# A change to a kernel

A Trainium2 kernel in Tile. Each change is traced through the code before it is run; then its result is given, and at the end why.

## The inputs

From the reference program:

~~~python
kernel_name = 'mk_perceiver_d4_seqx_r4_ac1f24'
~~~

The reference program's inputs, by name, type and shape:

~~~text
x: float32 [16, 64, 256]
ctx_768: float32 [16, 1024, 192]
mask_BxS2_bk0: bool [16, 1024]
L0_xattn_Wq: float32 [256, 256]
L0_xattn_Wk: float32 [256, 192]
L0_xattn_Wv: float32 [256, 192]
L0_xattn_Wo: float32 [256, 256]
L0_attn_ln_w: float32 [256]
L0_attn_ln_b: float32 [256]
L0_attn_in_proj_w: float32 [1288, 256]
L0_attn_conv_w: float32 [768, 4]
L0_attn_conv_b: float32 [768]
L0_attn_dt_bias: float32 [8]
L0_attn_A_log: float32 [8]
L0_attn_D: float32 [8]
L0_attn_norm_w: float32 [512]
L0_attn_out_proj_w: float32 [256, 512]
L0_ffn_gate_w: float32 [8, 256]
L0_ffn_up_w: float32 [8, 256, 256]
L0_ffn_up_b: float32 [8, 256]
L0_ffn_down_w: float32 [8, 256, 256]
L0_ffn_down_b: float32 [8, 256]
L0_ffn_sh_up_w: float32 [256, 256]
L0_ffn_sh_up_b: float32 [256]
L0_ffn_sh_down_w: float32 [256, 256]
L0_ffn_sh_down_b: float32 [256]
L1_xattn_Wq: float32 [256, 512]
L1_xattn_Wk: float32 [192, 512]
L1_xattn_Wv: float32 [192, 512]
L1_xattn_Wo: float32 [512, 256]
L1_xattn_bo: float32 [256]
L1_attn_norm_w: float32 [256]
L1_attn_in_proj_w: float32 [1024, 256]
L1_attn_in_proj_b: float32 [1024]
L1_attn_conv_w: float32 [512, 512, 4]
L1_attn_conv_b: float32 [512]
L1_attn_out_proj_w: float32 [256, 512]
L1_attn_out_proj_b: float32 [256]
L1_attn_A_log: float32 [512, 16]
L1_attn_D_param: float32 [512]
L1_attn_dt: float32 [512]
L1_attn_B_param: float32 [512, 16]
L1_attn_C_param: float32 [512, 16]
L1_ffn_gate_w: float32 [8, 256]
L1_ffn_w1: float32 [8, 256, 1024]
L1_ffn_b1: float32 [8, 1024]
L1_ffn_w2: float32 [8, 1024, 256]
L1_ffn_b2: float32 [8, 256]
L2_xattn_Wq: float32 [256, 512]
L2_xattn_Wk: float32 [192, 512]
L2_xattn_Wv: float32 [192, 512]
L2_xattn_Wo: float32 [512, 256]
L2_xattn_bo: float32 [256]
L2_attn_in_proj_w: float32 [1024, 256]
L2_attn_conv_w: float32 [512, 1, 4]
L2_attn_conv_b: float32 [512]
L2_attn_x_proj_w: float32 [48, 512]
L2_attn_dt_proj_w: float32 [512, 16]
L2_attn_dt_proj_b: float32 [512]
L2_attn_A_log: float32 [512, 16]
L2_attn_D: float32 [512]
L2_attn_norm_w: float32 [512]
L2_attn_out_proj_w: float32 [256, 512]
L2_ffn_gate_w: float32 [8, 256]
L2_ffn_correction_bias: float32 [8]
L2_ffn_Wg: float32 [8, 256, 128]
L2_ffn_Wu: float32 [8, 256, 128]
L2_ffn_Wd: float32 [8, 128, 256]
L2_ffn_Wg_s: float32 [256, 128]
L2_ffn_Wu_s: float32 [256, 128]
L2_ffn_Wd_s: float32 [128, 256]
L3_xattn_ln_x_g: float32 [192]
L3_xattn_ln_x_b: float32 [192]
L3_xattn_ln_l_g: float32 [256]
L3_xattn_ln_l_b: float32 [256]
L3_xattn_qn_g: float32 [64]
L3_xattn_kn_g: float32 [64]
L3_xattn_Wq: float32 [256, 256]
L3_xattn_Wkv: float32 [512, 192]
L3_xattn_Wlkv: float32 [512, 256]
L3_xattn_Wo: float32 [256, 256]
L3_xattn_bo: float32 [256]
L3_attn_Wq: float32 [256, 256]
L3_attn_Wk: float32 [256, 256]
L3_attn_Wv: float32 [256, 256]
L3_attn_Wo: float32 [256, 256]
L3_ffn_wg: float32 [256, 8]
L3_ffn_w1: float32 [8, 256, 1024]
L3_ffn_b1: float32 [8, 1024]
L3_ffn_w2: float32 [8, 1024, 256]
L3_ffn_b2: float32 [8, 256]
~~~

## The kernel

This version passes the check below. Parts that the changes do not touch are left out, as marked.

~~~python
from contextlib import ExitStack
import concourse.bass as bass
import concourse.tile as tile
from concourse import bass_utils, mybir
from concourse._compat import with_exitstack
from concourse.masks import make_identity
F32 = mybir.dt.float32
U8 = mybir.dt.uint8
AF = mybir.ActivationFunctionType
ALU = mybir.AluOpType
AX = mybir.AxisListType
PSUM = bass.MemoryType.PSUM
P = 128
B, TQ, D = 16, 64, 256
N = B * TQ
# ... lines 16 to 21 left out
        self.at, self.n = {}, 0
# ... lines 23 to 55 left out
class Net:
    def __init__(self, ctx, tc, a):
# ... lines 58 to 61 left out
        self.resid = ctx.enter_context(tc.tile_pool(name="resid", bufs=1))
# ... lines 63 to 80 left out
        self.xnT = self.resid.tile([P, 2, N], F32, name="xnT")
# ... lines 82 to 126 left out
    def col(self, name, i=0, n=1, p=P):
        lo, hi = COLS.at[name]
        return self.pcol[:p, lo + i : lo + i + n]
    def cols(self, name):
# ... lines 131 to 157 left out
    def mm(self, out, lhsT, rhs, start=True, stop=True):
        self.in_order(self.nc.tensor.matmul(out, lhsT=lhsT, rhs=rhs, start=start, stop=stop))
# ... lines 160 to 239 left out
    def xattn_direct(self, L):
# ... lines 241 to 248 left out
        with ExitStack() as es:
# ... lines 250 to 302 left out
            def project(b, piece):
# ... lines 304 to 306 left out
                c0, c1 = ctxs[b]
# ... lines 308 to 318 left out
            def projected(b, piece, ps):
                c0, c1 = ctxs[b]
                if piece < 2:
                    ms = slice(piece * P, (piece + 1) * P)
                    for n in range(2):
                        rows = slice(n * 64, (n + 1) * 64)
# ... lines 325 to 329 left out
                for i in range(2):
                    for n in range(2):
                        rows, jj = slice(n * 64, (n + 1) * 64), 2 * jh + i
# ... lines 333 to 354 left out
            def exps(ps, nm):
                pr = thr.tile([P, S], F32, tag="pr", name="pr", bufs=4)
                sm = self.small.tile([P, 1], F32, tag="sm", name="sm", bufs=4)
                act.activation(pr, ps, AF.Exp, bias=nm, accum_out=sm)
# ... lines 359 to 379 left out
            def keep(b):
# ... lines 381 to 383 left out
                act.mul(out, src[:, :, 1, :], side[:, 1:2])
# ... lines 385 to 402 left out
            steps = [(b, c) for b in range(B) for c in range(4)]
# ... lines 404 to 410 left out
            for i, (b, c) in enumerate(steps):
                ahead = steps[i + 1] if i + 1 < len(steps) else None
# ... lines 413 to 455 left out
    def xattn_folded(self, L):
# ... lines 457 to 465 left out
        with ExitStack() as es:
# ... lines 467 to 477 left out
            def norm(g):
                ts = slice(4 * g, 4 * g + 4)
# ... lines 480 to 488 left out
            def norm_T(g):
                for c, copy in enumerate((dve.tensor_copy, act.copy)):
# ... lines 491 to 493 left out
                    copy(self.xnT[:, c, g * 512 : (g + 1) * 512], ps)
            def queries(g, m, ahead=None):
                tok = slice(g * T, (g + 1) * T)
                qT = qTs[g, m] = two.tile([P, T], F32, tag="qT", name="qT", bufs=5)
                ps = bank("psq") if ahead is None else ahead
                for k in range(2):
                    self.mm(ps[:, :T], wq[:, k, m * P : (m + 1) * P], self.xnT[:, k, tok], k == 0, k == 1)
                if ahead is None:
                    dve.tensor_scalar(qT, ps[:, :T], float(DK**-0.5), None, ALU.mult)
                else:
                    act.mul(qT, ps[:, :T], float(DK**-0.5))
            def fold(g, m, other=False, early=False):
# ... lines 506 to 514 left out
                for i in range(2):
                    for hh in range(2):
                        r = slice(hh * DK, (hh + 1) * DK)
# ... lines 518 to 537 left out
            def scores(b, h, between):
                if h == 0:
                    load(b)
                c0, c1 = ctxs[b]
                qw = qws[b // G, h]
                pss = [bank("pss") for _ in range(4)]
                def score(k, u, i, rows, start, stop):
                    for qa in range(4):
                        self.mm(
                            pss[k][qa * 32 : (qa + 1) * 32, u * 256 : (u + 1) * 256],
                            qw[rows, i, b % G, k, u * 32 : (u + 1) * 32],
                            (c0, c1)[i][rows, :, qa, :],
# ... lines 550 to 552 left out
                for k in range(4):
                    for u in range(2):
                        score(k, u, 0, slice(0, P), u == 0, False)
                if between:
                    between()
                for kk in (0, 2):
                    for u in range(2):
                        for k in (kk, kk + 1):
                            score(k, u, 1, slice(k % 2 * 64, k % 2 * 64 + 64), False, u == 1)
# ... lines 562 to 577 left out
            def exps(pss, m):
                prs = [thr.tile([P, 4, 256], F32, tag="pr", name="pr", bufs=4) for _ in range(2)]
                sm = self.small.tile([P, 8], F32, tag="sm", name="sm", bufs=4)
                for i in range(8):
                    act.activation(
# ... lines 583 to 585 left out
                        bias=m[:, i : i + 1],
# ... lines 587 to 593 left out
            def shares(prs, sm, i):
                for k in range(4):
# ... lines 596 to 598 left out
                    else:
                        act.mul(prs[i][:, k, :], prs[i][:, k, :], c)
# ... lines 601 to 605 left out
            def values(b, js, cols=slice(0, 512)):
                if js[0] == 0 and cols.start == 0:
                    outs[b] = [ps_o.tile([P, 512], F32, tag="o0", name="o0"), None]
                for j in js:
                    pT = pTs[b][:, j].rearrange("p q x -> p (q x)")
                    self.mm(outs[b][0][:, cols], cxs[b][:, j, 0:P], pT[:, cols], j == 0, j == NKC - 1)
            def others(b, cols=slice(0, 512)):
                if cols.start == 0:
                    outs[b][1] = ps_o.tile([P, 512], F32, tag="o1", name="o1")
                for j in range(NKC):
                    rows = slice((j % 2) * 64, (j % 2 + 1) * 64)
                    pT = pTs[b][:, j].rearrange("p q x -> p (q x)")
                    self.mm(outs[b][1][rows, cols], cxs[b][:, j, P:C], pT[:, cols], j < 2, j >= NKC - 2)
            def keep(b):
                if b % G2 == 0:
                    ocs[b // G2] = one.tile([P, 2, H, T2], F32, tag="oc", name="oc")
                ts = slice(b % G2 * TQ, (b % G2 + 1) * TQ)
# ... lines 623 to 644 left out
            act.activation(self.small.tile([P, 1], F32, tag="scrap", name="scrap"), self.xnT[:, 1, 0:1], AF.Exp)
# ... lines 646 to 650 left out
            steps = [(b, h) for b in range(B) for h in range(2)]
# ... lines 652 to 658 left out
            for i, (b, h) in enumerate(steps):
                ahead = steps[i + 1] if i + 1 < len(steps) else None
                g, at = (i + 1) // 8, (i + 1) % 8
# ... lines 662 to 695 left out
                if h == 0 and 0 < g < B // G - 1:
                    folded(*fold(g + 1, at // 2))
# ... lines 698 to 717 left out
            for cols in (slice(0, 256), slice(256, 512)):
                values(B - 1, range(NKC), cols)
                others(B - 1, cols)
# ... lines 721 to 724 left out
    def mamba2(self):
        nc, tc, a = self.nc, self.tc, self.a
        dve, act = self.queue("dve", nc.vector), self.queue("act", nc.scalar)
        L = "L0_attn"
        HD, NH, T = 64, 8, TQ
        w_in = a[f"{L}_in_proj_wT"].rearrange("(k p) n -> p k n", p=P)
        wdt = self.w(w_in[:, :, 1280:1288], [P, 2, 8], "wdt")
# ... lines 732 to 734 left out
        halves = [slice(0, 64), slice(64, 128)]
        with ExitStack() as es:
# ... lines 737 to 740 left out
            big = front.enter_context(tc.tile_pool(name=f"{L}big", bufs=3, space=PSUM))
# ... lines 742 to 747 left out
            for c in range(4):
                nc.gpsimd.tensor_scalar(wo[:, c, :], wo[:, c, :], self.col(f"{L}_norm_w", c), None, ALU.mult)
            def half(g):
                for c in range(2):
# ... lines 752 to 754 left out
                    out = self.xnT[:, c, g * 512 : (g + 1) * 512]
                    w, b = self.col(f"{L}_ln_w", c), self.col(f"{L}_ln_b", c)
                    if c == 0:
                        dve.tensor_scalar(out, ps, w, b, ALU.mult, ALU.add)
                    else:
                        act.activation(out, ps, AF.Identity, bias=b, scale=w)
                first_products(g)
            pdt = big.tile([P, N], F32, tag="b", name="pdt")
            ahead = {c: big.tile([P, N], F32, tag="b", name="psx") for c in (4, 5)}
            def steps(g):
                for t in range(4 * g, 4 * g + 4):
                    for k in range(2):
                        self.mm(
                            pdt[:, t * NH : (t + 1) * NH],
                            self.xnT[:, k, t * P : (t + 1) * P],
                            wdt[:, k, :],
                            k == 0,
                            k == 1,
                        )
                        if t % 2 and k:
                            yield
            def first_products(g):
                cols = slice(g * 512, (g + 1) * 512)
                more = steps(g)
                for c in (4, 5):
                    for k in range(2):
                        self.mm(
                            ahead[c][:, cols], wx[:, k, (c) * P : (c + 1) * P], self.xnT[:, k, cols], k == 0, k == 1
# ... lines 783 to 787 left out
            xc = one.tile([P, 6, N], F32, name="xc")
            order = (4, 5, 0, 1, 2, 3)
            pss, accs = {}, {}
            def project(c):
# ... lines 792 to 794 left out
                ps = pss[c] = big.tile([P, N], F32, tag="b", name="psx")
                for n in range(2):
                    for k in range(2):
                        self.mm(
                            ps[:, n * 512 : (n + 1) * 512],
                            wx[:, k, c * P : (c + 1) * P],
                            self.xnT[:, k, n * 512 : (n + 1) * 512],
# ... lines 802 to 804 left out
            def tap(c):
                accs[c] = two.tile([P, B, T], F32, tag="cacc", name="cacc", bufs=4)
                act.mul(
                    accs[c].rearrange("p b t -> p (b t)"), pss[c], self.col(f"{L}_conv_w", 4 * c + 3)
                )
            def taps(c):
                src = pss[c].rearrange("p (b t) -> p b t", t=T)
                for k in (2, 1, 0):
                    d = 3 - k
                    dve.scalar_tensor_tensor(
                        accs[c][:, :, d:],
                        src[:, :, : T - d],
                        self.col(f"{L}_conv_w", 4 * c + k),
                        accs[c][:, :, d:],
# ... lines 819 to 821 left out
            def silu(c):
                act.activation(
                    xc[:, c, :], accs[c].rearrange("p b t -> p (b t)"), AF.Silu, bias=self.col(f"{L}_conv_b", c)
                )
            g1, b1 = self.first_norm(mv)
            def residual(t):
                act.activation(
                    self.X[:, t, :], self.X[:, t, :], AF.Identity, bias=b1[:, t : t + 1], scale=g1[:, t : t + 1]
# ... lines 830 to 843 left out
            def gate(t):
                pz = mids[-1].tile([P, 512], F32, tag="m", name="pz")
                for k in range(2):
                    self.mm(pz, self.xnT[:, k, t * P : (t + 1) * P], wz[:, k, :], k == 0, k == 1)
                act.activation(zs[:, t, :], pz, AF.Silu)
            project(4)
            bias = bc(self.bcast(f"{L}_dt_bias"), 1, NT)
            dve.tensor_tensor(dt, pdt[:, : NT * NH].rearrange("p (t h) -> p t h", h=NH), bias, ALU.add)
# ... lines 852 to 886 left out
            gate(0)
            project(3)
            gate(1)
# ... lines 890 to 892 left out
            gate(2)
            silu(1)
            gate(3)
            taps(3)
            silu(2)
            gate(4)
# ... lines 899 to 903 left out
            mids.append(tile_ps)
            xts, xds, ys, rss = {}, {}, {}, {}
            def scores(t):
                tok = slice(t * P, (t + 1) * P)
# ... lines 908 to 913 left out
                for b, r in enumerate(halves):
                    at = slice(t * P + b * T, t * P + (b + 1) * T)
                    self.mm(pg[r, :], xc[:, 4, at], xc[:, 5, at])
# ... lines 917 to 921 left out
                nc.gpsimd.tensor_tensor(xt, xt, bc(self.bcast(f"{L}_D"), 2, HD), ALU.mult)
# ... lines 923 to 949 left out
            for t in range(NT + 3):
                if t < NT:
                    scores(t)
                if 5 + t < NT:
                    gate(5 + t)
# ... lines 955 to 961 left out
    def conv_taps(self, pool, dve, act):
        nc = self.nc
        L = "L1_attn"
        def par(n):
            return self.cols(f"{L}_{n}")
# ... lines 967 to 1000 left out
    def mamba_conv(self):
        nc, tc, a = self.nc, self.tc, self.a
        dve, act = self.queue("dve", nc.vector), self.queue("act", nc.scalar)
        L = "L1_attn"
# ... lines 1005 to 1009 left out
        with ExitStack() as es:
# ... lines 1011 to 1015 left out
            lo, hi = ROWS.at[f"{L}_out_proj_b"]
# ... lines 1017 to 1026 left out
            gs = one.tile([P, 4, N], F32, name="gs")
            xt = one.tile([P, NT, P], F32, name="xt")
            yt = one.tile([P, NT, P], F32, name="yt")
            o = one.tile([P, 4, N], F32, name="o")
# ... lines 1031 to 1033 left out
            def project(c, n):
                ps = mid.tile([P, 512], F32, tag="m", name="psi")
                cols = slice(n * 512, (n + 1) * 512)
                for k in range(2):
                    self.mm(ps, w_in[:, k, c * P : (c + 1) * P], self.xnT[:, k, cols], k == 0, k == 1)
                    if k == 0:
                        yield
                b = self.col(f"{L}_in_proj_b", c)
                if c < 4:
                    out = xp[:, c, n * HB : (n + 1) * HB, 3:]
                    act.activation(out, ps.rearrange("p (b t) -> p b t", t=TQ), AF.Identity, bias=b)
                else:
                    act.activation(gs[:, c - 4, cols], ps, AF.Silu, bias=b)
# ... lines 1047 to 1054 left out
            def convolved(c, n):
# ... lines 1056 to 1065 left out
                ins = act.activation(
                    xs[c][:, n * HB : (n + 1) * HB], ps.rearrange("p (b t) -> p b t", t=TQ), AF.Silu, bias=self.col(f"{L}_conv_b", c)
                )
                started.append(ins.ins.name)
                yield
            def taps(c, lo, hi):
                x, K = xs[c][:, lo:hi], self.taps[:, c]
                name = f"acc{c}{lo}"
                acc, odd = (one.tile([P, hi - lo, TQ], F32, name=name + n) for n in "eo")
                dve.tensor_scalar(acc, x, K[:, 0:1], None, ALU.mult)
                dve.tensor_scalar(odd[:, :, 1:], x[:, :, : TQ - 1], K[:, 1:2], None, ALU.mult)
                for l in range(2, TQ):
                    y = (acc, odd)[l % 2][:, :, l:]
                    dve.scalar_tensor_tensor(y, x[:, :, : TQ - l], K[:, l : l + 1], y, ALU.mult, ALU.add)
                dve.tensor_tensor(acc[:, :, 1:], acc[:, :, 1:], odd[:, :, 1:], ALU.add)
                return c, slice(lo * TQ, hi * TQ), acc
            def gated(c, cols, acc):
                dve.tensor_tensor(o[:, c, cols], acc.rearrange("p b t -> p (b t)"), gs[:, c, cols], ALU.mult)
# ... lines 1084 to 1090 left out
            def toeplitz(i, more, every):
                T = two.tile([P, TB, TQ], F32, tag="T", name="T", bufs=4)
# ... lines 1093 to 1096 left out
                for d in range(TB):
                    if (i * TB + d) % every == 0:
                        next(more, None)
                    for r in (slice(0, 64), slice(64, 128)):
# ... lines 1101 to 1107 left out
            def rest():
                for i in (5, 6, 7):
                    for h in range(2):
                        yield from project(i, h)
                for t in range(0, NT, 2):
                    part(0, t)
                    part(0, t + 1)
                    yield
                gated(*sums[1])
                for t in range(0, NT, 2):
                    part(1, t)
                    part(1, t + 1)
                    yield
# ... lines 1121 to 1137 left out
            more = rest()
# ... lines 1139 to 1145 left out
            for g in range(2):
# ... lines 1147 to 1149 left out
                cols = slice(g * 512, (g + 1) * 512)
                dve.tensor_tensor(o[:, 3, cols], ps, gs[:, 3, cols], ALU.mult)
            def added(lo, hi):
                X = self.X[:, lo:hi, :]
                at = lo % 2
                nc.vector.tensor_tensor(X, X, pos[lo // 2][:, at : at + hi - lo], ALU.add)
# ... lines 1156 to 1170 left out
    def mamba1(self):
        nc, tc, a = self.nc, self.tc, self.a
        dve, act = self.queue("dve", nc.vector), self.queue("act", nc.scalar)
        L = "L2_attn"
        NS, G, TK, LAG = 16, 2, 512, 3
        NG = NS // G
        w_in = self.w(a[f"{L}_in_proj_wT"].rearrange("(k p) n -> p k n", p=P), [P, 2, 1024], "w_in")
        wx = self.w(a[f"{L}_x_proj_wT"].rearrange("(k p) n -> p k n", p=P), [P, 4, 64], "wx")
        wdt = self.w(a[f"{L}_dt_proj_wT"], [P, 512], "wdt")
        wo = self.w(a[f"{L}_out_proj_wT"].rearrange("(k p) n -> p k n", p=P), [P, 4, D], "wo")
        with ExitStack() as es:
            one = es.enter_context(tc.tile_pool(name=f"{L}one", bufs=1))
            dram = es.enter_context(tc.tile_pool(name=f"{L}dram", bufs=1, space=bass.MemoryType.DRAM))
            d_C = dram.tile([NS, N], F32, name="d_C")
            u = one.tile([P, 4, N], F32, name="u")
            zs = one.tile([P, NT, 512], F32, name="zs")
            duT = one.tile([P, NT, 512], F32, name="duT")
            Bt = one.tile([P, NT, NS], F32, name="Bt")
            dl2, dl3 = (one.tile([P, N], F32, name=n) for n in ("dl2", "dl3"))
            wA = one.tile([P, 4, NS], F32, name="wA")
            dAs = [one.tile([P, G, TK], F32, name=f"dA{i}") for i in range(3)]
            duh = es.enter_context(tc.tile_pool(name=f"{L}duh", bufs=1))
            ps_b = es.enter_context(tc.tile_pool(name=f"{L}ps_b", bufs=4, space=PSUM))
            proj = ExitStack()
            pone = proj.enter_context(tc.tile_pool(name=f"{L}pone", bufs=1))
            two = proj.enter_context(tc.tile_pool(name=f"{L}two", bufs=2))
            big = proj.enter_context(tc.tile_pool(name=f"{L}big", bufs=2, space=PSUM))
            self.norm_T(ps_b, "b")
            self.set_order(True)
            pss, accs = {}, {}
            def project(c):
                ps = pss[c] = big.tile([P, N], F32, tag="b", name="psi")
                for n in range(2):
                    for k in range(2):
                        self.mm(
                            ps[:, n * 512 : (n + 1) * 512],
                            w_in[:, k, c * P : (c + 1) * P],
                            self.xnT[:, k, n * 512 : (n + 1) * 512],
                            k == 0,
                            k == 1,
# ... lines 1211 to 1217 stand in the diff
                    d = 3 - k
                    dve.scalar_tensor_tensor(
                        accs[c][:, :, d:],
                        src[:, :, : TQ - d],
                        self.col(f"{L}_conv_w", 4 * c + k),
                        accs[c][:, :, d:],
                        ALU.mult,
                        ALU.add,
                    )
            def silu(c):
                act.activation(
                    u[:, c, :], accs[c].rearrange("p b t -> p (b t)"), AF.Silu, bias=self.col(f"{L}_conv_b", c)
                )
            def gate(t):
                ps = ps_b.tile([P, 512], F32, tag="b", name="psz")
                for k in range(2):
                    self.mm(ps, self.xnT[:, k, t * P : (t + 1) * P], w_in[:, k, 512:], k == 0, k == 1)
                return t, ps
            def gated_by(t, ps):
                act.activation(zs[:, t, :], ps, AF.Silu)
            xr = pone.tile([P, 512], F32, name="xr")
            def low(c):
                for n in range(2):
                    self.mm(px[n * 64 : (n + 1) * 64, :], wx[:, c, :], u[:, c, n * 512 : (n + 1) * 512], c == 0, c == 3)
            project(0)
            tap(0)
            taps(0)
            project(1)
            tap(1)
            taps(1)
            act.activation(wA.rearrange("p c n -> p (c n)"), self.cols(f"{L}_A_log"), AF.Exp)
            dve.tensor_scalar(wA, wA, -1.0, None, ALU.mult)
            order = mybir.DependencyInfo(mybir.DependencyClass.NoSync, mybir.DependencyReason.DATA)
            for c in range(4):
                ins = nc.gpsimd.tensor_scalar(wo[:, c, :], wo[:, c, :], self.col(f"{L}_norm_w", c), None, ALU.mult)
                tc.add_manual_dep(ins.ins, self.last_root.ins.name, order, reason="after the norm")
# ... lines 1254 to 1259 stand in the diff
            taps(2)
            silu(1)
            project(3)
            tap(3)
            taps(3)
# ... lines 1265 to 1270 stand in the diff
            first = [gate(1)]
            gated_by(*first.pop())
# ... lines 1273 to 1299 stand in the diff
            units = [(hf, g, c) for hf in range(2) for g in range(NG) for c in range(4)]
            def decays(i):
                hf, g, c = units[i]
                src = dls[c][:, hf * TK : (hf + 1) * TK].rearrange("p (b s) -> p b s", s=TQ)[:, :, 1:]
# ... lines 1304 to 1352 stand in the diff
            proj.close()
            ps_y = es.enter_context(tc.tile_pool(name=f"{L}ps_y", bufs=1, space=PSUM))
            thr = es.enter_context(tc.tile_pool(name=f"{L}thr", bufs=3))
            self.set_order(True)
            dBs, dgs, cbs, hs, rss, sqs = {}, {}, {}, {}, {}, {}
            py = ps_y.tile([P, 4, 512], F32, name="py")
            def inputs(hf, g, c, first=False):
                if c == 0:
                    cb = cbs[hf, g] = thr.tile([P, G, TK], F32, tag="cb", name="cb", bufs=2)
                    nc.sync.dma_start(out=cb, in_=bc(d_C[g * G : (g + 1) * G, hf * TK : (hf + 1) * TK], 0, P))
                    dgs[hf, g] = thr.tile([P, 4, P], F32, tag="dg", name="dg", bufs=3)
                d = dBs[hf, g, c] = thr.tile([P, 512], F32, tag="dB", name="dB", bufs=9)
                t = 4 * hf + c
                if first and c > 1:
                    dve.tensor_scalar(d, duT[:, t, :], Bt[:, t, g * G : g * G + 1], None, ALU.mult)
                else:
                    act.mul(d, duT[:, t, :], Bt[:, t, g * G : g * G + 1])
                act.mul(dgs[hf, g][:, c, :], self.ident, Bt[:, t, g * G + 1 : g * G + 2])
            def scan(i, n):
                hf, g, c = units[i]
                ch = slice(c * P, (c + 1) * P)
                pb = ps_b.tile([P, TK], F32, tag="b", name="pb")
                for t in range(4):
                    at = pb[:, t * P : (t + 1) * P]
                    if n == 0:
                        self.tr(at, dBs[hf, g, t][:, ch])
                    else:
                        self.mm(at, duT[:, 4 * hf + t, ch], dgs[hf, g][:, t, :])
# ... lines 1381 to 1390 left out
            def turn_into(t, ch, x, start, stop):
                self.in_order(
                    nc.tensor.matmul(
                        py[:, t, ch],
                        lhsT=x,
                        rhs=self.ident,
                        start=start,
                        stop=stop,
                        is_transpose=True,
                        skip_group_check=True,
                    )
                )
            def add(i, n):
                hf, g, c = units[i]
                ch = slice(c * P, (c + 1) * P)
                for t in range(4):
                    turn_into(
                        t,
                        ch,
                        hs[i][:, n, t * P : (t + 1) * P],
                        g == 0 and n == 0 and c == 0,
                        g == NG - 1 and n == G - 1 and c == 3,
                    )
# ... lines 1414 to 1420 stand in the diff
                if t == 0:
                    sqs[hf] = self.small.tile([P, 4], F32, tag="sums1", name="sums1")
                    rss[hf] = self.small.tile([P, 4], F32, tag="rs1", name="rs1")
            def square(hf, t):
                y, scrap, sq = zs[:, 4 * hf + t, :], duT[:, 4 * hf + t, :], sqs[hf][:, t : t + 1]
                if hf and t == 3:
                    dve.tensor_tensor_reduce(scrap, y, y, 1.0, 0.0, ALU.mult, ALU.add, sq)
                else:
                    act.activation(scrap, y, AF.Square, accum_out=sq)
            def roots(hf, lo, hi):
                self.rsqrt(rss[hf][:, lo:hi], sqs[hf][:, lo:hi], 1.0 / 512, 1e-8, hi - lo)
            def turned(hf, t):
                pt = ps_b.tile([P, 512], F32, tag="b", name="pty")
                for c in range(4):
                    self.tr(pt[:, c * P : (c + 1) * P], zs[:, 4 * hf + t, c * P : (c + 1) * P])
                at = (4 * hf + t) * P
                act.copy(u[:, :, at : at + P], pt.rearrange("p (c k) -> p c k", c=4))
# ... lines 1438 to 1447 left out
            for i in range(len(units) + LAG):
# ... lines 1449 to 1456 left out
                if i + 2 < len(units):
                    decays(i + 2)
# ... lines 1459 to 1471 left out
                at, late = divmod(i - turn - 1, 4)
                if 0 <= at < 4 and late == 0:
                    turned(0, at)
                if 0 <= at < 4 and late == 2:
                    output(0, at)
# ... lines 1477 to 1501 left out
    def context_weights(self):
        nc, L = self.nc, "L3_xattn"
# ... lines 1504 to 1511 left out
        def finish(pool):
            pb = pool.tile([P, 512], F32, tag="m", name="pbx")
            for k, n in enumerate((P, C1)):
                bk = own.tile([P, P], F32, name=f"bk{k}")
                nc.vector.tensor_scalar(bk, self.ones, self.col(f"{L}_ln_x_b", k), None, ALU.mult)
                self.mm(pb, bk[:n], wx[:n, k, :], k == 0, k == 1)
            nc.scalar.copy(bx, pb)
            for k in range(2):
                nc.vector.tensor_scalar(wx[:, k, :], wx[:, k, :], self.col(f"{L}_ln_x_g", k), None, ALU.mult)
# ... lines 1521 to 1526 left out
    def xattn3(self):
        nc, tc, a = self.nc, self.tc, self.a
        dve, act = self.queue("dve", nc.vector), self.queue("act", nc.scalar)
        L = "L3_xattn"
# ... lines 1531 to 1535 left out
        with ExitStack() as es:
# ... lines 1537 to 1561 left out
            nc.vector.tensor_scalar(
                gain, self.col(f"{L}_qn_g"), self.col(f"{L}_kn_g"), -(64**-0.5), ALU.mult, ALU.mult
            )
            row = one.tile([P, D], F32, name="row")
            lo, hi = ROWS.at[f"{L}_bo"]
            nc.scalar.dma_start(out=row, in_=a["prow"][:, lo:hi].to_broadcast([P, D]))
            qb = one.tile([P, 2, B, TQ], F32, name="qb")
            oT = one.tile([P, 2, N], F32, name="oT")
            kks, vvs = [], []
            for i in range(2):
                for lst, nm in ((kks, "kk"), (vvs, "vv")):
                    x = one.tile([P, KT, H, 64], F32, name=f"{nm}{i}")
                    nc.gpsimd.memset(x[64 - 64 * i : 128 - 64 * i, NKC], 0.0)
                    lst.append(x)
# ... lines 1576 to 1596 left out
            def latents(b):
                own = slice(b % 2 * 64, b % 2 * 64 + 64)
                if b % 2 == 0:
                    pl = mid.tile([P, 512], F32, tag="m", name="pkl")
                    for k in range(2):
                        self.mm(pl, self.xnT[:, k, b * TQ : b * TQ + P], wl[:, k, :], k == 0, k == 1)
# ... lines 1603 to 1609 left out
            def project(b, j):
                c0, c1 = ctxs[b]
                kk, vv = kks[b % 2], vvs[b % 2]
                pp = [mid.tile([P, 512], F32, tag="m", name="pkv") for _ in range(2)]
                for n in range(2):
                    jj = 4 * n + j
                    self.mm(pp[n], c0[:, jj * P : (jj + 1) * P], wx[:, 0, :], True, False)
                for n in range(2):
                    r = slice(n * 64, (n + 1) * 64)
# ... lines 1619 to 1631 left out
            def turn(pt, at, x):
                self.tr(pt[:, at * P : (at + 1) * P], x)
# ... lines 1634 to 1653 left out
            def scores(b, lo, hi):
                pss = [mid.tile([P, 512], F32, tag="m", name="pss") for _ in range(2)]
                for c in range(2):
                    for r in range(2):
                        u, rows = (r ^ c) * 64, slice(r * 64, r * 64 + 64)
                        self.mm(pss[c][u : u + 64, : hi - lo], qb[rows, c, b, :], st["kT"][rows, c, lo:hi])
# ... lines 1660 to 1691 left out
            def norm(g):
# ... lines 1693 to 1695 left out
                ts = slice(4 * g, 4 * g + 4)
# ... lines 1697 to 1702 left out
            def norm_T(g):
                for c in range(2):
# ... lines 1705 to 1707 left out
                    dve.tensor_scalar(
                        self.xnT[:, c, g * 512 : (g + 1) * 512],
                        ps,
                        self.col(f"{L}_ln_l_g", c),
                        self.col(f"{L}_ln_l_b", c),
# ... lines 1713 to 1715 left out
            def queries(i):
                ps = mid.tile([P, 512], F32, tag="m", name="psq")
                for t in range(2):
                    tt = 2 * i + t
                    for k in range(2):
                        self.mm(
                            ps[:, t * D : (t + 1) * D], self.xnT[:, k, tt * P : (tt + 1) * P], wq[:, k, :], k == 0, k == 1
# ... lines 1723 to 1726 left out
            def queries_T(i, q):
# ... lines 1728 to 1731 left out
                act.mul(qb[:, :, 4 * i : 4 * i + 4, :], pt.rearrange("p (c b q) -> p c b q", c=2, b=4), gain)
# ... lines 1733 to 1764 left out
            for b in range(B):
# ... lines 1766 to 1782 left out
                for c in range(2):
                    least(b, psl, S, KEYS, prs, nms, c)
                    least(b, pss, 512, S, prs, nms, c)
                    act.activation(prs[c], prs[c], AF.Exp, bias=nms[c], scale=-1.0, accum_out=sums[:, c : c + 1])
# ... lines 1787 to 1789 left out
                act.mul(prs[0], prs[0], sums[:, 0:1])
# ... lines 1791 to 1795 left out
                act.mul(prs[1], prs[1], sums[:, 1:2])
# ... lines 1797 to 1845 left out
    def attn3(self):
        nc, tc, a = self.nc, self.tc, self.a
        dve, act = self.queue("dve", nc.vector), self.queue("act", nc.scalar)
        L = "L3_attn"
# ... lines 1850 to 1855 left out
        with ExitStack() as es:
# ... lines 1857 to 1865 left out
            for i in range(2):
                aug = one.tile([P, 2 * H, 32], F32, name=f"aug{i}")
                nc.gpsimd.memset(aug, 0.0)
                augs.append(aug)
            for i in range(4):
                v = one.tile([P, H, HD + 1], F32, name=f"v{i}")
                nc.gpsimd.memset(v, 1.0)
                vs.append(v)
# ... lines 1874 to 1881 left out
            def project(t):
                tok = slice(t * P, (t + 1) * P)
                ps = mid.tile([P, 512], F32, tag="m", name="pqk")
                for k in range(2):
                    self.mm(ps, self.xnT[:, k, tok], wqk[:, k], k == 0, k == 1)
                pv = mid.tile([P, 512], F32, tag="m", name="pv")
                for k in range(2):
                    self.mm(pv[:, :D], self.xnT[:, k, tok], wv[:, k, :], k == 0, k == 1)
# ... lines 1890 to 1899 left out
            def channels(t):
                pts = []
                for i in range(2):
# ... lines 1903 to 1906 left out
                    pts.append(pt)
# ... lines 1908 to 1911 left out
            def queries(t):
                qb = st[t]["qb"] = two.tile([P, 4, 2, 4, TQ], F32, tag="qb", name="qb")
                src = st[t].pop("t")[0].rearrange("p c (b q) -> p c b q", q=TQ)
                for h in range(2):
                    act.mul(qb[:, :, :, h, :], src, own[:, h : h + 1])
                for h in range(2, 4):
                    dve.tensor_scalar(qb[:, :, :, h, :], src, own[:, h : h + 1], None, ALU.mult)
            def scores(t):
                qb, ka = st[t].pop("qb"), st[t].pop("ka")
                ps = ps_s.tile([P, 8, 2, TQ], F32, tag="s", name="pss")
                for g in range(8):
                    c, h = divmod(2 * g, 4)
                    for b in range(2):
                        for hh in range(2):
                            r = slice(64 * hh, 64 * hh + 64)
# ... lines 1927 to 1943 left out
            def values(t):
# ... lines 1945 to 1947 left out
                for h in range(H):
                    for b in range(2):
                        r = slice(b * 64, (b + 1) * 64)
# ... lines 1951 to 2005 left out
    def logits(self, ps, wg, ts):
        for t in ts:
            for k in range(2):
                self.mm(ps[:, t * 8 : (t + 1) * 8], self.xnT[:, k, t * P : (t + 1) * P], wg[:, k, :], k == 0, k == 1)
    def wide(self, ps, w, c, n):
        cols = slice(n * 512, (n + 1) * 512)
        for k in range(2):
            self.mm(ps[:, cols], w[:, k, c * P : (c + 1) * P], self.xnT[:, k, cols], k == 0, k == 1)
# ... lines 2014 to 2038 left out
    def add_down_bias(self, comb, i, big, mid, pool, more=None):
        nc = self.nc
        pc = big.tile([P, N], F32, tag="b", name="pc")
# ... lines 2042 to 2044 left out
        cT = pool.tile([9, N], F32, name="combT")
        nc.gpsimd.memset(cT, 1.0)
        nc.vector.tensor_copy(cT[:8], pc[:8, :])
        for t in range(NT):
            tok = slice(t * P, (t + 1) * P)
# ... lines 2050 to 2054 left out
    def experts(self, comb, hidden, act, w_up, w_down, b_up, big, mid, two, between):
        nc = self.nc
        HC = hidden // P
        for e in range(8):
            wu, wd = w_up(e), w_down(e)
            hT = two.tile([P, HC, N], F32, tag="hT", name="hT")
            for c in range(HC):
                ps = big.tile([P, N], F32, tag="b", name="pu")
                for n in range(2):
                    for k in range(2):
                        self.mm(
                            ps[:, n * 512 : (n + 1) * 512],
                            wu[:, k, c * P : (c + 1) * P],
                            self.xnT[:, k, n * 512 : (n + 1) * 512],
# ... lines 2069 to 2071 left out
                nc.scalar.activation(hT[:, c, :], ps, act, bias=self.col(b_up, e * HC + c))
# ... lines 2073 to 2081 left out
    def moe_pools(self, es, L, tiles=2):
        tc = self.tc
        return (
            es.enter_context(tc.tile_pool(name=f"{L}one", bufs=1)),
            es.enter_context(tc.tile_pool(name=f"{L}two", bufs=2)),
            es.enter_context(tc.tile_pool(name=f"{L}big", bufs=tiles, space=PSUM)),
            es.enter_context(tc.tile_pool(name=f"{L}mid", bufs=4, space=PSUM)),
        )
    def choose(self, wg, d_x, one, mid):
        nc = self.nc
        J = 2 * NT
# ... lines 2093 to 2097 left out
        gate = one.tile([P, 2, NT], F32, name="gate")
# ... lines 2099 to 2102 left out
        def logits(g):
            for t in range(4 * g, 4 * g + 4):
                for k in range(2):
                    nc.tensor.matmul(
                        pg[:, t * 8 : (t + 1) * 8],
                        lhsT=self.xnT[:, k, t * P : (t + 1) * P],
# ... lines 2109 to 2138 left out
        dve.tensor_reduce(gate, prod, AX.X, ALU.add)
        return p, oh, pq[:, :P].rearrange("p (e j) -> p e j", e=8), upto, prod, gate
    def over_both(self, p, gate, eps, one):
        dve = self.queue("dve", self.nc.vector)
        z = one.tile([P, 2, NT], F32, name="z")
        dve.tensor_tensor(z[:, 0], gate[:, 0], gate[:, 1], ALU.add)
# ... lines 2145 to 2158 left out
    def slots(self, place, oh, r, gate, comb, val, i, NG, one, big, mid, taken):
# ... lines 2160 to 2166 left out
        at = one.tile([P, J, NG + 1], F32, name="at")
# ... lines 2168 to 2170 left out
        dve.tensor_tensor(at, bc(sl, 2, NG + 1), bc(self.nth[:, : NG + 1], 1, J), ALU.is_gt)
        dve.tensor_reduce(low, at[:, :, 1:], AX.X, ALU.add)
        dve.scalar_tensor_tensor(low, low, -float(P), sl, ALU.mult, ALU.add)
        pool.tensor_tensor(at[:, :, :NG], at[:, :, :NG], at[:, :, 1:], ALU.subtract)
        spot = self.spot.rearrange("p k t -> p (k t)")
        pool.tensor_tensor(val[:, 0, :, :NG], at[:, :, :NG], bc(spot, 2, NG), ALU.mult)
# ... lines 2177 to 2186 left out
        for h in range(4):
            js = slice(h * J // 4, (h + 1) * J // 4)
# ... lines 2189 to 2191 left out
        rows = one.tile([P, 3, P], F32, name="rows")
        dve.tensor_copy(rows[:, 0], pi[:, :P])
        pf = mid.tile([P, 512], F32, tag="m", name="pf")
        self.mm(pf[:, :32], rows[:, 0], self.fold)
        src, to = (one.tile([P, NG], I32, name=f"at{k}") for k in range(2))
        dve.tensor_copy(src, pf[:, :NG])
        got = taken(src)
        pool.tensor_tensor(gate, gate, bc(r, 1, 2), ALU.mult)
        pool.tensor_tensor(val[:, 1, :, :NG], at[:, :, :NG], bc(gate.rearrange("p k t -> p (k t)"), 2, NG), ALU.mult)
        pool.tensor_tensor(val[:, 2, :, :NG], at[:, :, :NG], bc(self.token, 2, NG), ALU.mult)
        pb = [big.tile([P, 2, D], F32, tag="b", name="pb") for _ in range(4)]
        for k in range(2):
            for q in range(4):
                rg = slice(32 * q, 32 * q + 9)
# ... lines 2206 to 2209 left out
        act.copy(rows[:, 1:], pw)
        for k in range(2):
            self.mm(pf[:, 32 + 32 * k : 64 + 32 * k], rows[:, 1 + k], self.fold)
# ... lines 2213 to 2232 left out
    def expert(self, xg, n, wu, wd, bias, act, weight, to, g, d_y, sent, big, mid, two, full=1):
# ... lines 2234 to 2243 left out
        for c in range(HC):
            if c % (2 * per) == 0:
                pus = [big.tile([P, per, W], F32, tag="b", name="pu") for _ in range(2)]
# ... lines 2247 to 2249 left out
            nc.scalar.activation(hT[:, c, :], ps, act, bias=bias[:, c : c + 1])
        y = two.tile([P, full, D], F32, tag="y", name="y")
        po = mid.tile([P, 512], F32, tag="m", name="pd")
        for i in range(n):
# ... lines 2254 to 2260 left out
            ins = nc.gpsimd.indirect_dma_start(
# ... lines 2262 to 2265 left out
                bounds_check=2 * N - 1,
# ... lines 2267 to 2270 left out
            sent.append(ins.ins.name)
        return y
    def numbers(self, one):
        row = one.tile([P, N], F32, name="numbers")
        self.nc.gpsimd.iota(row, [[1, N]], base=0, channel_multiplier=0, allow_small_or_imprecise_dtypes=True)
# ... lines 2276 to 2280 left out
    def add_sent(self, d_y, sent, last, src, g, row, one, pool, mid):
# ... lines 2282 to 2288 left out
        for t in range(NT):
            yk = pool.tile([P, 2, D], F32, tag="yk", name="yk", bufs=NT)
            ins = nc.sync.dma_start(out=yk, in_=d_y.rearrange("(k t p) d -> t p k d", t=NT, p=P)[t])
            for other in sent:
                self.tc.add_manual_dep(ins.ins, other, sync, reason="sent rows")
# ... lines 2294 to 2305 left out
    def ffn0(self):
        nc, a = self.nc, self.a
        L = "L0_ffn"
# ... lines 2309 to 2311 left out
        with ExitStack() as es:
            one, two, big, mid = self.moe_pools(es, L)
# ... lines 2314 to 2347 left out
    def ffn1(self):
        nc, tc, a = self.nc, self.tc, self.a
        L = "L1_ffn"
        NG = 2 * N // P + 7
        I32 = mybir.dt.int32
        wg = self.w(a[f"{L}_gate_wT"].rearrange("(k p) n -> p k n", p=P), [P, 2, 8], "wg")
        with ExitStack() as es:
            one, two, big, mid = self.moe_pools(es, L, 4)
# ... lines 2356 to 2361 left out
            p, oh, pq, seen, prod, gate = self.choose(wg, d_x, one, mid)
# ... lines 2363 to 2386 left out
            rows, ups, downs, xTs, hTs, pus, pds, ys = ({} for _ in range(8))
# ... lines 2388 to 2476 left out
        a, L = self.a, "L2_ffn"
# ... lines 2478 to 2482 left out
    def ffn2(self):
        nc, a = self.nc, self.a
        L = "L2_ffn"
        NG, I = 4, P
        wg = self.w(a[f"{L}_gate_wT"].rearrange("(k p) n -> p k n", p=P), [P, 2, 8], "wg")
        with ExitStack() as es:
            finish = self.context_weights()
            one, two, big, mid = self.moe_pools(es, L)
# ... lines 2491 to 2540 left out
    def ffn3(self):
        nc, a = self.nc, self.a
        L = "L3_ffn"
        CAP = 2 * N // 8
        wg = self.w(a[f"{L}_wg"].rearrange("(k p) n -> p k n", p=P), [P, 2, 8], "wg")
        with ExitStack() as es:
            one, two, big, mid = self.moe_pools(es, L, 4)
# ... lines 2548 to 2556 left out
            p, oh, pq, _, prod, gate = self.choose(wg, d_x, one, mid)
# ... lines 2558 to 2571 left out
            for e in range(8):
# ... lines 2573 to 2576 left out
                bias = self.col(f"{L}_b1", e * 8, 8)
                rest = wu, wd, bias, AF.Relu, weight, to
# ... lines 2579 to 2603 left out
    L = "L0_xattn"
# ... lines 2605 to 2608 left out
    for L in ("L1_xattn", "L2_xattn"):
# ... lines 2610 to 2613 left out
    L = "L0_attn"
    d[f"{L}_in_proj_wT"] = i[f"{L}_in_proj_w"].T
    d[f"{L}_out_proj_wT"] = i[f"{L}_out_proj_w"].T
    L = "L1_attn"
# ... lines 2618 to 2620 left out
    L = "L2_attn"
# ... lines 2622 to 2704 left out
~~~

## The check

Each version is built for the chip and then run in the instruction-level simulator with its race detector on. The run must end, and the outputs must be finite and agree with the reference within bounds. A version can fail by a data race, a semaphore race, a deadlock, NaN or inf, wrong values, a read of memory that it has not written, or a refusal by the build. The simulator fills memory that was never written with NaN and refuses most reads of bytes that still belong to an earlier tile. Tile gives a tile its slot at its first write; tiles of one tag take their slots in the order in which the code first writes them, while other ready work may be reordered; a deadlock over slots is found when the kernel is built. The race detector takes semaphore waits and drains, with what follows from them, as order. Queue order serves between TensorE's matmuls and transposes, except in the row-tile case below; on another engine it does not order a compute instruction's write after an earlier compute instruction's read, whatever the distance. It also counts as data races, when nothing orders them, two engines on one PSUM bank and 32-partition quadrant, reads included; two matmuls from different row tiles of one tiling mode into one bank and quadrant; and two Pool instructions in which different Q7 cores both read or both write the same 16 partitions, the cores being counted from each operand's start partition. A wait on an engine's compute instruction covers its earlier compute instructions. Most reads of SBUF or PSUM bytes last written under another tensor's name are refused, padding included.

## Change 1, to the kernel above

~~~diff
--- before.py
+++ after.py
@@ -1211,7 +1211,10 @@
                         )
             def tap(c):
                 accs[c] = two.tile([P, B, TQ], F32, tag="cacc", name="cacc")
-                act.mul(accs[c].rearrange("p b t -> p (b t)"), pss[c], self.col(f"{L}_conv_w", 4 * c + 3))
+                acc = accs[c].rearrange("p b t -> p (b t)")
+                for n in range(2):
+                    cols = slice(n * 512, (n + 1) * 512)
+                    act.mul(acc[:, cols], pss[c][:, cols], self.col(f"{L}_conv_w", 4 * c + 3))
             def taps(c):
                 src = pss[c].rearrange("p (b t) -> p b t", t=TQ)
                 for k in (2, 1, 0):
@@ -1254,6 +1257,10 @@
             for dA in dAs:
                 ins = nc.gpsimd.memset(dA, 0.0)
                 tc.add_manual_dep(ins.ins, self.last_root.ins.name, order, reason="after the norm")
+            dus = [u[:, c, :] for c in range(4)]
+            skips = [duh.tile([P, N], F32, name=f"skip{c}") for c in (0, 1)] + [self.xnT[:, k, :] for k in (0, 1)]
+            def skip(c):
+                act.mul(skips[c], u[:, c, :], self.col(f"{L}_D", c))
             silu(0)
             project(2)
             tap(2)
@@ -1265,6 +1272,7 @@
             first = [gate(0)]
             silu(2)
             gated_by(*first.pop())
+            skip(0)
             px = ps_b.tile([P, 512], F32, tag="b", name="px")
             low(0)
             low(1)
@@ -1273,27 +1281,28 @@
             low(2)
             silu(3)
             low(3)
+            skip(1)
             dve.tensor_copy(xr, px)
             for n in range(2):
                 nc.sync.dma_start(out=d_C[:, n * 512 : (n + 1) * 512], in_=xr[64 * n + 48 : 64 * n + 64, :])
             xn = self.xn.rearrange("p t d -> p (t d)")
             dls = [xn[:, :N], xn[:, N:], dl2, dl3]
             es_, ws = (pone.tile([P, 4, N], F32, name=n) for n in ("es", "ws"))
-            def steps(c0):
-                for c in (c0, c0 + 1):
-                    pss[c] = big.tile([P, N], F32, tag="b", name="psd")
+            def step(c):
+                pss[c] = big.tile([P, N], F32, tag="b", name="psd")
                 for n in range(2):
-                    for c in (c0, c0 + 1):
-                        r = 64 * n + 32 * (c % 2)
-                        rows = slice(r, r + NS)
-                        self.mm(pss[c][:, n * 512 : (n + 1) * 512], wdt[rows, c * P : (c + 1) * P], xr[rows, :])
+                    r = 64 * n + 32 * (c % 2)
+                    rows = slice(r, r + NS)
+                    self.mm(pss[c][:, n * 512 : (n + 1) * 512], wdt[rows, c * P : (c + 1) * P], xr[rows, :])
             def exp(c):
                 bias = self.col(f"{L}_dt_proj_b", c)
                 act.activation(es_[:, c], pss[c], AF.Abs, bias=bias)
+                if c > 1:
+                    act.activation(dls[c], pss[c], AF.Relu, bias=bias)
                 act.activation(es_[:, c], es_[:, c], AF.Exp, scale=-1.0)
+            def positive(c):
+                dve.tensor_scalar(dls[c], pss[c], self.col(f"{L}_dt_proj_b", c), 0.0, ALU.add, ALU.max)
             def rest(c):
-                bias = self.col(f"{L}_dt_proj_b", c)
-                dve.tensor_scalar(dls[c], pss[c], bias, 0.0, ALU.add, ALU.max)
                 dve.tensor_scalar(ws[:, c], es_[:, c], 1.0, None, ALU.add)
                 dve.scalar_tensor_tensor(es_[:, c], ws[:, c], 1.0, es_[:, c], ALU.subtract, ALU.subtract)
                 dve.tensor_tensor(dls[c], dls[c], es_[:, c], ALU.subtract)
@@ -1304,49 +1313,54 @@
                 for n in range(G):
                     out = dAs[i % 3][:, n, :].rearrange("p (b s) -> p b s", s=TQ)[:, :, 1:]
                     act.activation(out, src, AF.Exp, scale=wA[:, c, g * G + n : g * G + n + 1])
-            steps(0)
+            for c in (0, 1):
+                step(c)
             pB = ps_b.tile([P, 4, P], F32, tag="b", name="pB")
             for j in range(4):
                 self.tr(pB[:, j, :], xr[:, j * P : (j + 1) * P])
+            zps = [gate(2)]
             exp(0)
+            positive(0)
+            exp(1)
+            positive(1)
+            for c in (2, 3):
+                step(c)
+            zps += [gate(3), gate(4)]
+            exp(2)
+            exp(3)
             rest(0)
-            exp(1)
             dve.tensor_copy(
                 Bt.rearrange("p (h j) n -> p j h n", h=2), pB.rearrange("p j (h x) -> p j h x", h=2)[:, :, :, NS : 2 * NS]
             )
-            rest(1)
-            zps = [gate(2), gate(3)]
-            steps(2)
-            zps += [gate(4), gate(5)]
-            exp(2)
-            rest(2)
-            exp(3)
-            rest(3)
+            zps.append(gate(5))
+            for c in (1, 2):
+                rest(c)
             for c in range(4):
                 act.activation(ws[:, c], ws[:, c], AF.Ln)
-            dus = [self.xnT[:, 0, :], self.xnT[:, 1, :]] + [duh.tile([P, N], F32, name=f"du{c}") for c in (2, 3)]
             def product(c):
                 dve.tensor_tensor(dls[c], dls[c], ws[:, c], ALU.add)
                 dve.tensor_tensor(dus[c], dls[c], u[:, c, :], ALU.mult)
-                nc.gpsimd.tensor_scalar(u[:, c, :], u[:, c, :], self.col(f"{L}_D", c), None, ALU.mult)
             def by_tokens(hf, c):
                 pt = ps_b.tile([P, 512], F32, tag="b", name="ptd")
                 for j in range(4):
                     t = 4 * hf + j
                     self.tr(pt[:, j * P : (j + 1) * P], dus[c][:, t * P : (t + 1) * P])
                 act.copy(duT[:, hf * 4 : hf * 4 + 4, c * P : (c + 1) * P], pt.rearrange("p (t q) -> p t q", q=P))
+            rest(3)
             for x in zps:
                 gated_by(*x)
             for t in (6, 7):
                 gated_by(*gate(t))
             product(0)
+            product(1)
             by_tokens(0, 0)
             decays(0)
-            product(1)
             by_tokens(0, 1)
+            skip(2)
             product(2)
+            decays(1)
             by_tokens(0, 2)
-            decays(1)
+            skip(3)
             product(3)
             by_tokens(0, 3)
             self.set_order(False)
@@ -1414,7 +1428,7 @@
                 if g == 1 + c and n == 0:
                     for t in range(4):
                         at = (4 * hf + t) * P
-                        turn_into(t, ch, u[:, c, at : at + P], False, False)
+                        turn_into(t, ch, skips[c][:, at : at + P], False, False)
             def gated(hf, t):
                 y = zs[:, 4 * hf + t, :]
                 dve.tensor_tensor(y, py[:, t, :], y, ALU.mult)
~~~

### Trace

1. The hunks in order.
   - Hunk 1: `tap` splits one `act.mul` into two 512-column halves of `pss[c]` (one PSUM bank each) and of `accs[c]`.
   - Hunk 2: `dus` becomes four slices of `u`. `skips` is two `duh` tiles plus two slices of `self.xnT`. A new `skip(c)` runs on ScalarE.
   - Hunk 3: `skip(0)` is placed after `gated_by(*first.pop())`.
   - Hunk 4: `skip(1)` follows `low(3)`. `steps(c0)` becomes `step(c)`. `exp` gains a Relu for c > 1, `positive` is new, and `rest` loses its max line.
   - Hunk 5: the calls of `step`, `exp`, `positive`, `rest`, `gate`, Ln, `product`, `skip` and `decays` are reordered. The Pool multiply inside `product` is gone, and the tiles `du2` and `du3` are gone.
   - Hunk 6: `turn_into` reads `skips[c]` in place of `u`.

2. `tap`. `ps[:, n * 512 : (n + 1) * 512]` is 2 KiB per partition, so half 0 is the first bank of the `big` tile and half 1 the second. Can ScalarE read bank 0 while TensorE writes bank 1? Those are different banks, which the Trainium skill (PSUM page) permits. Can `taps(c)` on VectorE meet the second half's read? `taps` reads and writes `accs[c][:, :, d:]` over all 16 batches, so it depends on both halves of the product. `acc[:, cols]` over both trips covers all 1024 columns. This place is sound.

3. `skips` and the in-place product. `skip(0)` reads `u[:, 0, :]`, written by `silu(0)` earlier in the code. `skip(1)` reads what `silu(1)` wrote. `skip(2)` and `skip(3)` stand ahead of `product(2)` and `product(3)`, which overwrite `u[:, c, :]`. So each skip sees the unmultiplied u.
   - `low(0)` to `low(3)` also read `u`, all ahead of any product.
   - For `self.xnT` the last printed readers in this phase are `gate(6)` and `gate(7)`, both written before `skip(2)`. The write-after-read is a tracked dependency on a named tile.
   - `duh` held two [P, N] tiles before and holds two now, so space does not grow.
   - The operands are SBUF for ScalarE with a [P, 1] scale, which is legal.

4. `turn_into(t, ch, skips[c][:, at : at + P], ...)` for hf = 0 reads columns 0 to 511, and for hf = 1 columns 512 to 1023. `turned(0, t)` writes `u` at columns t*128 for t below 4, while the hf = 1 half of `dus` lies at 512 and above. The calls of `by_tokens(1, c)` fall in omitted loop lines. On the printed lines the halves do not overlap.

5. `step(c)`. For c = 0 the rows are 0 to 15 for bank 0 and 64 to 79 for bank 1. For c = 1 they are 32 to 47 and 96 to 111 in the other `big` slot. Do two row tiles share a bank? Each (c, n) pair has its own bank. `step(2)` reuses psd0's slot, which is released by the Abs of `exp(0)` and by `positive(0)`, both earlier in the code. `step(3)` likewise needs `exp(1)` and `positive(1)`, also earlier. No cycle arises. ScalarE and VectorE both read `pss[0]`; these are accesses to one tile that Tile serialises by bank.

6. `ps_b`, four slots. After `px` and gate 1 come `pB`, then gates 2, 3 and 4: four live tiles. Gate 5 is the fifth. `pB` is last read by `dve.tensor_copy(Bt.rearrange(...), pB...)`, which stands before `zps.append(gate(5))`. That VectorE copy follows `rest(0)`, which needs only `exp(0)`. `exp(2)` and `exp(3)` need `step(2)` and `step(3)`, which precede gate 5 on TensorE. The gates 2 to 5 are read by `gated_by` before `gate(6)` is written. No slot waits on a later reader.

7. Relu for c = 2, 3: `act.activation(dls[c], pss[c], AF.Relu, bias=bias)` gives max(x + b, 0), the same as `positive`. It writes `dl2` and `dl3`, which exist in `one`. For c = 0, 1 `positive` writes the `xn` halves. `rest(c)` later does `dls[c] - es_[:, c]`, so each `dls[c]` is written first.

8. The softplus chain through `ws`, taken per c. The first and only writer that fills `ws[:, c]` is `dve.tensor_scalar(ws[:, c], es_[:, c], 1.0, None, ALU.add)` inside `rest(c)`. The reader is `act.activation(ws[:, c], ws[:, c], AF.Ln)` in `for c in range(4)`. Question: does each trip of the Ln loop stand after the matching `rest`?
   - c = 0: `rest(0)` stands after `exp(3)`, before the loop. Written.
   - c = 1 and c = 2: `for c in (1, 2): rest(c)` stands directly before the loop. Written.
   - c = 3: `rest(3)` stands after the definitions of `product` and `by_tokens`, just before `for x in zps:`. The Ln loop has already been emitted by then.

   So the last Ln trip reads `ws[:, 3]`, columns 3072 to 4095 of that tile, before any instruction has written them. The loop bound is 4 and was not shortened.

9. Could some other line fill those bytes under the name `ws`? `es_, ws = (pone.tile([P, 4, N], F32, name=n) for n in ("es", "ws"))` only declares. `exp` writes `es_` and `dls`; `positive` writes `dls`; no memset of `ws` is printed, and every line from the declaration to `set_order(False)` is visible. Could the scheduler move `rest(3)` ahead of the Ln? Dependencies follow code order. The Ln reads and writes `ws[:, 3]` first, so the `rest(3)` write is ordered after it. The read is therefore early on every schedule. `ws` has its slot by then, from the write in `rest(0)`, so no slot wait stops it.

10. What the read finds: either bytes that no one wrote, or bytes last written under an earlier tile's name, since `pone` lies in SBUF that earlier layers could have used. Both are reads of memory not written by this tile. If the run went on, `rest(3)` would overwrite `ws[:, 3]` with 1 + e, and `product(3)` would add 1 + e in place of its logarithm. The result for c = 3 would then be finite but wrong.

11. The remaining reorder: `decays(0)` reads `dls[0]` after `product(0)`, and `decays(1)` reads `dls[1]` after `product(1)`. `by_tokens(0, c)` follows `product(c)` each time. These agree.

12. Weighing: the premature Ln on `ws[:, 3]` is certain on every schedule and comes before the wrong values it would cause in `product(3)`. No race or slot cycle was found. The forecast is a refused read of bytes that `ws` has not yet written, with wrong values behind it as the lesser possibility.

Verdict before the run: it reads memory that it has not written, or goes out of bounds (chance of passing: 3 in 100).

### Result

The version read memory that it had not written, or went out of bounds.

~~~text
RuntimeError: Attempt to read data for sbuf tensor ws_19545 (id: 1564) accessed memory that's potentially conflicting with
  - pT_18960 (line 537, id: 1514)
  - pr_19052 (line 579, id: 1518)
~~~

## Trying a fix

Step 8 found it: the last trip of the `AF.Ln` loop reads `ws[:, 3]` ahead of `rest(3)`. The message's `ws_19545` is that tile, and `pT_18960` and `pr_19052` are the earlier tensors whose bytes the read met. The repair puts `rest(3)` before the loop.

~~~diff
--- before.py
+++ after.py
@@ -1334,5 +1334,5 @@
             )
             zps.append(gate(5))
-            for c in (1, 2):
+            for c in (1, 2, 3):
                 rest(c)
             for c in range(4):
@@ -1347,5 +1347,4 @@
                     self.tr(pt[:, j * P : (j + 1) * P], dus[c][:, t * P : (t + 1) * P])
                 act.copy(duT[:, hf * 4 : hf * 4 + 4, c * P : (c + 1) * P], pt.rearrange("p (t q) -> p t q", q=P))
-            rest(3)
             for x in zps:
                 gated_by(*x)
~~~

With `rest(3)` ahead of the loop, all four slices of `ws` are written before their `Ln`. No VectorE instruction stood between the two places, so that queue keeps its order. ScalarE now waits for `rest(3)`, which needs only `exp(3)`, already earlier, so no slot cycle arises. A second fault could still hide in the new `skips` or in left-out loop lines that use `dus`; the printed lines show none. Chance of passing: 88 in 100.

The patched version passed the check.

The pass confirms that each trip of the `Ln` loop now comes after its `rest`, and that no second fault showed in the new `skips`; the patched version was not run on a chip. The patch cures the order and keeps the rest of the change. It gives up the late place of `rest(3)`: the fourth `Ln`, which stood ahead of the last gates on ScalarE in change 1 too, now waits for it. By the printed lines, a three-trip loop with the fourth `Ln` between `rest(3)` and `product(3)` would also put each `Ln` after its `rest`; that form was not run.

## Why change 1 failed

The deciding rule is the checker's: most reads of bytes last written under another tensor's name are refused, this `Ln`'s read among them. In the kernel before the change `rest(3)` stood directly before the `Ln` loop, which protected it.

A chip would be harmed as well (not run): the late `rest(3)` overwrites `ws[:, 3]` with 1 + e, and `product(3)` adds that in place of its logarithm.

The trace in hindsight. The forecast was right. Step 8 decided it, by matching each `Ln` trip with its `rest`; steps 9 and 10 closed the other writers and foresaw both the refusal and the wrong value behind it. One remark in step 6 is false: `rest(0)` does not need only `exp(0)`, because it also reads `dls[0]`, which `positive(0)` writes; that call stands earlier too, so the step's conclusion holds. The message settles step 10's open alternative: the bytes were those of earlier tiles. Step 4 rests partly on loop lines left out. The run stopped at this read, but the patched version keeps the new `tap`, `skips`, `step` order and slots and passed, so the simulator found no fault in them there.

To carry over. When calls of a helper are regrouped around a loop that consumes their slices, list which index each call writes and check that every trip of the loop comes after its own writer.
